# A change to a kernel

A Trainium2 kernel in raw Bass. Each change is traced through the code before it is run; then its result is given, and at the end why.

## The inputs

From the reference program:

~~~python
kernel_name = 'mk_seq_postln_d1_jaxref_r8_0fd8a5'
~~~

The reference program's inputs, by name, type and shape:

~~~text
L0_attn_x: float32 [32, 256, 128]
L0_attn_Ws: float32 [16, 128]
L0_attn_bs: float32 [16]
L0_attn_Wi: float32 [16, 128]
L0_attn_bi: float32 [16]
L0_attn_Wo: float32 [128, 16]
L0_attn_bo: float32 [128]
L0_attn_Wg: float32 [128, 128]
L0_attn_bg: float32 [128]
L0_attn_ln_w: float32 [128]
L0_attn_ln_b: float32 [128]
L0_attn_A: float32 [16, 16]
L0_ffn_gate_w: float32 [8, 128]
L0_ffn_gate_b: float32 [8]
L0_ffn_w1: float32 [8, 128, 176]
L0_ffn_b1: float32 [8, 176]
L0_ffn_w3: float32 [8, 128, 176]
L0_ffn_b3: float32 [8, 176]
L0_ffn_w2: float32 [8, 176, 128]
L0_ffn_b2: float32 [8, 128]
L0_ffn_sw1: float32 [128, 176]
L0_ffn_sb1: float32 [176]
L0_ffn_sw3: float32 [128, 176]
L0_ffn_sb3: float32 [176]
L0_ffn_sw2: float32 [176, 128]
L0_ffn_sb2: float32 [128]
~~~

## The kernel

This version passes the check below. Parts that the changes do not touch are left out, as marked.

~~~python
import concourse.bass as bass
from concourse import mybir
from contextlib import ExitStack
def rnn_gate_moe_block(nc, x, Ws, bs, Wi, bi, Wo, bo, Wg, bg, ln_w, ln_b, A,
                       gate_w, gate_b, w1, b1, w3, b3, w2, b2, sw1, sb1, sw3, sb3, sw2, sb2, out):
    fp32, bf16, int32 = mybir.dt.float32, mybir.dt.bfloat16, mybir.dt.int32
    ALU, ACT, AX = mybir.AluOpType, mybir.ActivationFunctionType, mybir.AxisListType
    B, S, D = x.shape
    N = A.shape[0]
    E, _, H = w1.shape
    P = 128
    STEPS = 16
    TOK = B * STEPS
    Q = TOK // P
    TILES = S // STEPS
    REST = H - P
    EPS = 1e-5
    FILLER, TAKEN = -2e30, -1e30
    ROUNDER = float(2 ** 23)
    CHUNKS = (8, 8)
    FIRST = [sum(CHUNKS[:c]) for c in range(len(CHUNKS))]
    LAST = [FIRST[c] + CHUNKS[c] - 1 for c in range(len(CHUNKS))]
    PAGE, HALF = 2 * P, 2
    PAGES = [(2 * TOK * t + E * (PAGE - 1)) // PAGE for t in CHUNKS]
    STRIDE = [TOK * t + PAGE for t in CHUNKS]
    ROW = D + 2
    DEST, GAIN = D, D + 1
    SLOTS_OUT = 2 * TOK * TILES
    W1A, W3A, WB, W2A, W2B, WIDE = 0, P, 2 * P, 3 * P, 4 * P, 5 * P
    BIAS = WB + REST
    REST3 = 64
    ONE, LARGE = 64, 64.0
    AT = dict(load=-56, in_stats=-44, in_rstd=-42, in_scale=-34, in_norm=-27, xnT=-19, xnT_out=-17, gate=-14, gate_out=-11, u=-5,
              ho=16, og=19, ogT=21, x1=23, mid_stats=24, mid_root0=25, mid_root1=26, mid_root2=27, mid_root3=28,
              mid_norm0=29, mid_norm1=30, second=32, x1T=32, x1T_out=34, logits=40, logits_out=42, shared=37)
    SOON = 11
    AT_SOON = dict(AT, og=18, ogT=19, x1=20, mid_stats=20, mid_root0=21, mid_root1=21, mid_root2=21, mid_root3=21, mid_norm0=22, mid_norm1=22,
                   second=23, x1T=23, x1T_out=24, logits=26, logits_out=27, shared=29)
    GROUPS = [(0, 1), (2, 3), (4, 5), (6,), (7,), (8, 9), (10, 11), (12, 13), (14,), (15,)]
    ROUTE = dict(top=43, tanh=44, exp=47, score=48, best=49, take=50, choose=51, rank=52, place=54, weigh=57, count=57, table=58, scatter=58)
    ROUTE_SOON = dict(top=28, tanh=29, exp=30, score=31, best=32, take=33, choose=33, rank=35, place=36, weigh=37, count=37, table=38, scatter=38)
    PAD_AT, PAGE_AT = (59, 50), (78, 56)
    LOOK, LOOK_DENSE = 6, 4
    NX, NW, NH, NY, NT, NE, NL, NG, NS, NP, NB = 10, 7, 3, 5, 5, 8, 5, 3, 8, 3, 4
    LATE, HELD_BACK = 6, 6
    STAGES = ("T", "xT", "w3a", "w1a", "wb", "t3a", "za", "t3b", "zb", "silu", "down", "down_too", "out", "send")
    SPARSE = dict(zip(STAGES, (0, 0, 1, 2, 3, 3, 4, 5, 6, 8, 10, 11, 13, 14)))
    MIXED = dict(zip(STAGES, (0, 1, 3, 3, 4, 4, 5, 5, 6, 7, 9, 9, 10, 11)))
    BEHIND = dict(zip(STAGES, (0, 0, 1, 1, 1, 1, 1, 2, 2, 2, 4, 4, 4, 5)))
    DENSE = dict(zip(STAGES, (0, 0, 1, 1, 1, 1, 1, 1, 1, 1, 3, 3, 3, 4)))
    def at(what, k):
        return STEPS * k + (AT_SOON if k >= SOON else AT)[what]
    def routed(what, b):
        k = GROUPS[b][-1]
        return STEPS * k + (ROUTE_SOON if k >= SOON else ROUTE)[what]
    def event(what, n, after=0):
        found = [k for k in range(TILES) if at(what, k) == n - after]
        return found[0] if found else None
    def group(what, n):
        found = [b for b in range(len(GROUPS)) if routed(what, b) == n]
        return found[0] if found else None
    def group_of(k):
        return next(b for b, tiles in enumerate(GROUPS) if k in tiles)
    def chunk_of(k):
        return max(c for c in range(len(CHUNKS)) if FIRST[c] <= k)
    def closes(b):
        return GROUPS[b][-1] in LAST
    def lay_out_units():
        start = {}
        for k in range(TILES - HELD_BACK):
            for g in range(2):
                start[at("shared", k) + 8 * g] = ("shared", k, g)
        j = 0
        for c in range(len(CHUNKS)):
            lo = STEPS * LAST[c] + PAGE_AT[c]
            if c + 1 < len(CHUNKS):
                hi = STEPS * LAST[c + 1] + PAGE_AT[c + 1]
                chain = [n for n in range(lo, STEPS * TILES) if n not in start]
                after = [n for n in range(max(lo, STEPS * TILES), hi) if n not in start]
                early = PAGES[c] - LATE
                for i in range(early):
                    start[chain[i * len(chain) // early]] = ("page", j, c)
                    j += 1
                units = [("page", j + i, c) for i in range(LATE)]
                units += [("shared", k, g) for k in range(TILES - HELD_BACK, TILES) for g in range(2)]
                for i, unit in enumerate(units):
                    start[after[i * len(after) // len(units)]] = unit
                j += LATE
            else:
                for n in range(lo, lo + PAGES[c]):
                    start[n] = ("page", j, c)
                    j += 1
        return [(n, *start[n]) for n in sorted(start)]
    UNITS = lay_out_units()
    UNIT_AT = {unit[0]: u for u, unit in enumerate(UNITS)}
    SHARED_UNIT = {unit[2:4]: u for u, unit in enumerate(UNITS) if unit[1] == "shared"}
    UNIT_OF_PAGE = {unit[2]: u for u, unit in enumerate(UNITS) if unit[1] == "page"}
    BASE_PAGE = [sum(PAGES[:c]) for c in range(len(CHUNKS))]
    HELD = [(at("x1T", k), at("x1T_out", k) + 1) for k in range(TILES)]
    HELD += [(routed("rank", b), routed("place", b)) for b in range(len(GROUPS))]
    HELD += [(routed("count", b), routed("table", b)) for b in range(len(GROUPS)) if closes(b)]
    def lay_out_stages():
        slots, pages = [], []
        for n, kind, *rest in UNITS:
            if n < STEPS * LAST[0] + PAGE_AT[0] - 1:
                pace = SPARSE
            elif n < STEPS * LAST[-1] + PAGE_AT[-1]:
                pace = MIXED if n < STEPS * TILES - 4 else BEHIND
            else:
                pace = DENSE
            slot = {what: n + pace[what] for what in STAGES}
            if kind == "page":
                step = pace["xT"] - pace["T"]
                if slots:
                    slot["T"] = max(slot["T"], slots[-1]["xT"])
                if rest[0] >= NP:
                    slot["T"] = max(slot["T"], pages[-NP]["wb"] + 1 - step)
                while any(a < slot["T"] + step and slot["T"] < b or a == slot["T"] for a, b in HELD):
                    slot["T"] += 1
                slot["xT"] = max(slot["xT"], slot["T"] + step)
            if slots:
                old = slots[-1]
                if kind == "shared":
                    slot["T"] = slot["xT"] = old["xT"]
                slot["w3a"] = max(slot["w3a"], old["t3a"], slot["xT"] + (kind == "page"))
                slot["w3a"] = max(slot["w3a"], at("x1T_out", rest[0]) + 1) if kind == "shared" else slot["w3a"]
                slot["w1a"] = max(slot["w1a"], old["za"], slot["w3a"])
                slot["wb"] = max(slot["wb"], old["zb"])
                slot["wb"] = max(slot["wb"], slot["w1a"])
                slot["t3a"] = max(slot["t3a"], slot["w3a"])
                slot["za"] = max(slot["za"], slot["t3a"], slot["w1a"], slots[-2]["silu"] if len(slots) > 1 else 0)
                slot["t3b"] = max(slot["t3b"], slot["wb"], slot["t3a"])
                slot["zb"] = max(slot["zb"], slot["t3b"], slot["za"])
                slot["silu"] = max(slot["silu"], slot["zb"], slots[-NH]["down_too"] if len(slots) >= NH else 0)
                slot["down"] = max(slot["down"], slot["silu"] + 1, old["out"])
                slot["down_too"] = max(slot["down_too"], slot["down"])
                slot["out"] = max(slot["out"], slot["down_too"])
                slot["send"] = max(slot["send"], slot["out"] + 1)
                for what in STAGES:
                    slot[what] = max(slot[what], old[what])
            slots.append(slot)
            if kind == "page":
                pages.append(slot)
        return slots
    SLOT = lay_out_stages()
    def stage(what, n):
        return [u for u, slot in enumerate(SLOT) if slot[what] == n]
    def units_at(n, *whats):
        return [u for u, slot in enumerate(SLOT) if any(slot[what] == n for what in whats)]
    def pages_at(what, n):
        return [(u, UNITS[u][2]) for u in stage(what, n) if UNITS[u][1] == "page"]
    def page_start(j):
        return UNITS[UNIT_OF_PAGE[j]][0]
    LOAD_AT = []
    for c in range(len(CHUNKS)):
        for j in range(BASE_PAGE[c], BASE_PAGE[c] + PAGES[c]):
            n = page_start(j) - (LOOK if c + 1 < len(CHUNKS) else LOOK_DENSE)
            if j >= NW:
                n = max(n, SLOT[UNIT_OF_PAGE[j - NW]]["down_too"])
            if j >= NX:
                n = max(n, SLOT[UNIT_OF_PAGE[j - NX]]["send"])
            LOAD_AT.append(max(n, LOAD_AT[-1]) if LOAD_AT else n)
    SUM_AT = {}
    for c in range(len(CHUNKS)):
        done = SLOT[UNIT_OF_PAGE[BASE_PAGE[c] + PAGES[c] - 1]]["send"] + 4
        for i in range(CHUNKS[c]):
            SUM_AT[FIRST[c] + i] = done + (4 * i if c + 1 < len(CHUNKS) else 3 * i)
    SUM_SLOT = {n: k for k, n in SUM_AT.items()}
    SUM_ORDER = sorted(SUM_AT, key=SUM_AT.get)
    TURN = {k: i for i, k in enumerate(SUM_ORDER)}
    def summed(n, after):
        return SUM_SLOT.get(n - after)
    BEGIN, END = -48, max(SUM_AT.values()) + 14
    def scatters(n):
        found = []
        for b, tiles in enumerate(GROUPS):
            first = routed("scatter", b)
            rate = 1 if len(tiles) > 1 and tiles[0] < SOON else 2
            if n >= first:
                found += [(b, i) for i in range(2 * Q * len(tiles)) if n == first + i // rate]
        return found
    xv = x.rearrange("b (k tq q) d -> k b tq (q d)", tq=STEPS // Q, q=Q)
    ov = out.rearrange("b (k tq q) d -> k b tq (q d)", tq=STEPS // Q, q=Q)
    with ExitStack() as ctx:
        def sb(name, shape, dt=fp32):
            return ctx.enter_context(nc.sbuf_tensor(name, shape, dt))
        def pb(name, shape=(P, TOK)):
            return ctx.enter_context(nc.psum_tensor(name, list(shape), fp32))
        def sem(name):
            return ctx.enter_context(nc.semaphore(name))
        xs = [nc.dram_tensor(f"xs{c}", (E * STRIDE[c] + PAGE, ROW), fp32).ap() for c in range(len(CHUNKS))]
        ys = nc.dram_tensor("ys", (SLOTS_OUT + PAGE, D), fp32).ap()
        packed = nc.dram_tensor("packed", (E, P, WIDE), fp32).ap()
        ident = sb("ident", [P, P])
        neghalf = sb("neghalf", [P, Q])
        primer = sb("primer", [P, Q])
        root_a, root_b = sb("root_a", [P, Q]), sb("root_b", [P, Q])
        tri_f, tri = sb("tri_f", [P, P]), sb("tri", [P, P], bf16)
        ones = sb("ones", [P, P], bf16)
        region_i = [sb(f"region_i{c}", [P, E], int32) for c in range(len(CHUNKS))]
        region = [sb(f"region{c}", [P, E], bf16) for c in range(len(CHUNKS))]
        lower = sb("lower", [1, E, E])
        at_i, at_f = sb("at_i", [1, max(PAGES)], int32), sb("at_f", [1, max(PAGES)])
        start_i, start_f = sb("start_i", [1, E], int32), [sb(f"start_f{c}", [1, E]) for c in range(len(CHUNKS))]
        pad = sb("pad", [P, HALF, ROW])
        xpT = [sb(f"xpT{i}", [D, PAGE]) for i in range(NP)]
        ws_t, wi_t, wsi_t = xpT[0][0:N, 0:D], xpT[0][0:N, D:2 * D], xpT[2][0:N, 0:D]
        wo_t = sb("wo_t", [D, N])
        vrow, vcol = xpT[2][0:32, D:2 * D], sb("vcol", [P, 32])
        brow = sb("brow", [4 * (E + 1), P])
        wg_t, gw_t, a_t = xpT[1][:, 0:D], xpT[1][0:E, D:2 * D], sb("a_t", [N, N])
        wsiT, woT, wgT, aT = sb("wsiT", [D, P]), sb("woT", [P, D]), sb("wgT", [D, D]), sb("aT", [P, P])
        gwT = sb("gwT", [D, E])
        bu, bgh = sb("bu", [N, 1]), sb("bgh", [D, 1])
        gb = sb("gb", [P, E])
        bgc, lnw, lnb = (vcol[:, i:i + 1] for i in range(3))
        bsc, bic = vcol[0:N, 3:4], vcol[0:N, 4:5]
        weights = sb("weights", [P, E + 1, WIDE])
        xt = [sb(f"xt{i}", [P, Q, D]) for i in range(NT)]
        xn = sb("xn", [P, Q, D])
        xnT = [sb(f"xnT{i}", [D, TOK]) for i in range(2)]
        gth = [sb(f"gth{i}", [D, TOK]) for i in range(NG)]
        hT = [sb(f"hT{i}", [P, TOK]) for i in range(2)]
        og = sb("og", [D, TOK])
        x1r = [sb(f"x1r{i}", [P, Q, D]) for i in range(2)]
        x1 = sb("x1", [P, NE * 2 * Q, ROW])
        x1T = [sb(f"x1T{i}", [D, TOK]) for i in range(NS)]
        yb = [sb(f"yb{k}", [P, Q, D]) for k in range(TILES)]
        NORMS = {"in": 2, "mid": 2, "out": 3}
        stats = {w: [sb(f"stats_{w}{i}", [P, Q, 6]) for i in range(NORMS[w])] for w in NORMS}
        mv = {w: [sb(f"mv_{w}{i}", [P, Q, 2]) for i in range(NORMS[w])] for w in NORMS}
        ve = {w: [sb(f"ve_{w}{i}", [P, Q]) for i in range(NORMS[w])] for w in NORMS}
        rstd = {w: [sb(f"rstd_{w}{i}", [P, Q]) for i in range(NORMS[w])] for w in NORMS}
        shift = {w: [sb(f"shift_{w}{i}", [P, Q]) for i in range(NORMS[w])] for w in NORMS}
        J = 2 * Q
        lg = [sb(f"lg{i}", [P, J, E]) for i in range(2)]
        row = {w: sb(f"row_{w}", [P, J]) for w in ("max", "sum", "inv")}
        ex8 = {w: sb(f"ex8_{w}", [P, J, E]) for w in ("ls", "th", "den", "rec", "r1", "r2", "ex", "sc", "wt")}
        bz, taken = sb("bz", [P, J, 2 * E]), sb("taken", [P, J, 2 * E])
# ... lines 240 to 252 left out
        end_f = sb("end_f", [1, E])
        page_expert = [sb(f"page_expert{c}", [1, PAGES[c]], int32) for c in range(len(CHUNKS))]
        page_first = [sb(f"page_first{c}", [1, PAGES[c]], int32) for c in range(len(CHUNKS))]
        page_end = [sb(f"page_end{c}", [1, E], int32) for c in range(len(CHUNKS))]
        xp = [sb(f"xp{i}", [P, HALF, ROW]) for i in range(NX)]
        wp = [sb(f"wp{i}", [P, WIDE]) for i in range(NW)]
# ... lines 259 to 267 left out
        pt, p1, p3, ph, py = pb("pt"), pb("p1"), pb("p3"), pb("ph"), pb("py")
# ... lines 269 to 288 left out
        dest_made, pad_made, pad_stored = sem("dest_made"), sem("pad_made"), sem("pad_stored")
        xs_scattered = [sem(f"xs_scattered{b}") for b in range(len(GROUPS))]
        xp_loaded, wp_loaded = [sem(f"xp_loaded{i}") for i in range(NX)], [sem(f"wp_loaded{i}") for i in range(NW)]
        xpT_ps, xpT_ready, w3_ps = sem("xpT_ps"), sem("xpT_ready"), sem("w3_ps")
# ... lines 293 to 300 left out
        def wait(eng, s, v):
            if v > 0:
                eng.wait_ge(s, v)
        def step_cols(t):
            tq, q = divmod(t, Q)
            return slice(q * P + tq, (q + 1) * P, STEPS // Q)
        def x1_rows(k, c):
            first = (k % NE) * 2 * Q + c * Q
            return x1[:, first:first + Q, 0:D]
        def scattered(b):
            return 16 * 2 * Q * len(GROUPS[b])
        TABLE, ROOT = 10, 10
        GUESS = float(0x5f3759df)
        def page_done(j):
            return 32 * (j // NY + 1)
        @block.sync
        def _(sp):
            def one_row(v):
                return v.rearrange("(a d) -> a d", a=1)
            def load_x(k):
                if k >= NT:
                    sp.wait_ge(v_ready, k - NT + 1)
                sp.dma_start(xt[k % NT][:, :, :].rearrange("p q d -> p (q d)"), xv[k]).then_inc(x_loaded[k % NT], 16)
# ... lines 324 to 346 left out
            def pads(c):
                sp.wait_ge(table_ready, c + 1)
                for e in range(E):
                    end = sp.value_load(page_end[c][0:1, e:e + 1], min_val=e * STRIDE[c], max_val=e * STRIDE[c] + TOK * CHUNKS[c])
                    sp.dma_start(xs[c][bass.ds(end, PAGE), :].rearrange("(p h) f -> p (h f)", h=HALF),
                                 pad[:, :, :].rearrange("p h f -> p (h f)")).then_inc(pad_stored, 16)
            def load_page(j, c):
                i = j - BASE_PAGE[c]
                if i == 0:
                    sp.wait_ge(pad_stored, 16 * (len(CHUNKS) + E * (c + 1)))
                    for b in range(group_of(FIRST[c]), group_of(LAST[c]) + 1):
                        sp.wait_ge(xs_scattered[b], scattered(b))
# ... lines 359 to 368 left out
                sp.dma_start(wp[j % NW][:, :], packed[bass.ds(expert, 1)].rearrange("a p f -> (a p) f")).then_inc(wp_loaded[j % NW], 16)
            loads = [(LOAD_AT[j], j, c) for c in range(len(CHUNKS)) for j in range(BASE_PAGE[c], BASE_PAGE[c] + PAGES[c])]
            firsts = {k: c for c, k in enumerate(FIRST)}
            for n in range(BEGIN, END):
# ... lines 373 to 375 left out
                if n == 14:
# ... lines 377 to 379 left out
                    sp.wait_ge(pad_made, 3)
                    for c in range(len(CHUNKS)):
                        sp.dma_start(xs[c][E * STRIDE[c]:E * STRIDE[c] + PAGE, :].rearrange("(p h) f -> p (h f)", h=HALF),
                                     pad[:, :, :].rearrange("p h f -> p (h f)")).then_inc(pad_stored, 16)
                for c in range(len(CHUNKS)):
                    if n == STEPS * LAST[c] + PAD_AT[c]:
                        pads(c)
# ... lines 387 to 405 left out
        def _(g):
# ... lines 407 to 412 left out
            def constants():
# ... lines 414 to 417 left out
                g.iota(pad[:, :, DEST].bitcast(int32), pattern=[[1, HALF]], base=SLOTS_OUT, channel_multiplier=HALF).then_inc(pad_made, 1)
                for c in range(len(CHUNKS)):
                    g.iota(region_i[c][:, :], pattern=[[STRIDE[c] // P, E]], base=0, channel_multiplier=0)
                g.iota(at_i[:, :], pattern=[[PAGE, max(PAGES)]], base=0, channel_multiplier=0)
# ... lines 422 to 429 left out
            def rsqrt(w, turn):
                i = turn % NORMS[w]
                g.wait_ge(ve_ready[w], turn + 1)
                wait(g, normed[w], turn - NORMS[w] + 1)
                g.tensor_tensor(out=rstd[w][i][:, :], in0=ve[w][i][:, :], in1=neghalf[:, :], op=ALU.pow).then_inc(pool_r[w], 1)
            def add_loaded(i):
                g.wait_ge(yl_loaded[i % NL], 16 * (i // NL + 1))
                wait(g, yo_ready, i - 1)
                g.tensor_tensor(out=ysum[i % 2][:, :, :], in0=yl[i % NL][:, :, 0, :], in1=yl[i % NL][:, :, 1, :],
                                op=ALU.add).then_inc(ysum_ready, 1)
            def scatter_in(b, i):
                t, rest = divmod(i, 2 * Q)
                c, q = divmod(rest, Q)
                k = GROUPS[b][t]
                if i == 0:
                    g.wait_ge(gain_ready, b + 1)
                    g.wait_ge(dest_made, GROUPS[b][-1] + 1)
                    g.wait_ge(second_copied, 16 * (GROUPS[b][-1] + 1))
                r = (k % NE) * 2 * Q + c * Q + q
                g.indirect_dma_start(out=xs[chunk_of(k)][:, :],
                                     out_offset=bass.IndirectOffsetOnAxis(ap=place_i[b % NB][:, c, t * Q + q:t * Q + q + 1], axis=0),
                                     in_=x1[:, r, :], in_offset=None).then_inc(xs_scattered[b], 16)
            def scatter_out(j):
                g.wait_ge(evacuated, UNIT_OF_PAGE[j] + 1)
                for h in range(HALF):
                    g.indirect_dma_start(out=ys[:, :],
                                         out_offset=bass.IndirectOffsetOnAxis(ap=xp[j % NX][:, h, DEST:DEST + 1].bitcast(int32), axis=0),
                                         in_=yp[j % NY][:, h, :], in_offset=None,
                                         bounds_check=SLOTS_OUT - 1, oob_is_err=False).then_inc(y_scattered[j % NY], 16)
# ... lines 459 to 482 left out
        def _(act):
# ... lines 484 to 488 left out
            def normalize(w, turn, src, dst, groups):
                i = turn % NORMS[w]
                act.wait_ge(shift_ready[w], turn + 1)
                for q in groups:
                    ins = nc.scalar.activation(dst[:, q, :], src[:, q, :], ACT.Identity, scale=rstd[w][i][:, q:q + 1],
                                               bias=shift[w][i][:, q:q + 1])
                if groups[-1] == Q - 1:
                    ins.then_inc(normed[w], 1)
            def bias_of(u, col, height, base=0):
                if UNITS[u][1] == "shared":
                    return weights[base:base + height, E, BIAS + col:BIAS + col + 1]
                return wp[UNITS[u][2] % NW][base:base + height, BIAS + col:BIAS + col + 1]
            def third_a(u):
                wait(act, za_ready, u - 1)
                act.wait_ge(w3_ps, u + 1)
                nc.scalar.activation(t3a[u % 2][:, :], p3[:, 0:PAGE], ACT.Identity, bias=bias_of(u, 1, P)).then_inc(t3a_ready, 1)
            def third_b(u):
                wait(act, zb_ready, u - 1)
                act.wait_ge(wb_ps, u + 1)
                nc.scalar.activation(t3b[u % 2][:, :], ph[REST3:REST3 + REST, 0:PAGE], ACT.Identity,
                                     bias=bias_of(u, 3, REST, REST3)).then_inc(t3b_ready, 1)
            def silu(u):
                wait(act, down_ps, u - NH + 1)
                act.wait_ge(za_ready, u + 1)
                act.wait_ge(zb_ready, u + 1)
                nc.scalar.activation(hid[u % NH][:, :], z[u % 2][:, :], ACT.Silu).then_inc(hid_ready, 1)
            for n in range(BEGIN, END):
# ... lines 516 to 552 left out
                if b is not None:
                    act.wait_ge(route_step, 22 * b + 2)
                    j = Q * len(GROUPS[b])
                    nc.scalar.activation(ex8["th"][:, 0:j, :], ex8["ls"][:, 0:j, :], ACT.Tanh, scale=0.125).then_inc(th_ready, 1)
                for u, j in pages_at("xT", n):
# ... lines 558 to 581 left out
        def _(v):
            count_of = [0]
            def link(ins):
                count_of[0] += 1
                ins.then_inc(setup_dve, 1)
                v.wait_ge(setup_dve, count_of[0])
# ... lines 588 to 596 left out
            def state_weights():
                v.wait_ge(state_weights_loaded, 16 * 4)
                link(tt(out=wsi_t[:, :], in0=ws_t[:, :], in1=wi_t[:, :], op=ALU.add))
                v.wait_ge(setup_tr, 1)
                t = p1
                link(nc.vector.tensor_copy(vcol[:, :], t[:, 320:352]))
                tt(out=bu[:, :], in0=bsc, in1=bic, op=ALU.add)
                nc.vector.tensor_scalar(out=bgh[:, :], in0=bgc, scalar1=0.5, scalar2=None, op0=ALU.mult)
                nc.vector.tensor_copy(wsiT[:, 0:N], t[:, 0:N])
                nc.vector.tensor_copy(wgT[:, :], t[:, 144:144 + D])
                nc.vector.tensor_copy(aT[0:N, 0:N], t[0:N, 272:272 + N]).then_inc(state_weights_ready, 1)
            def other_weights():
# ... lines 609 to 619 left out
                v.wait_ge(consts_set, 1)
                for c in range(len(CHUNKS)):
                    nc.vector.tensor_copy(region[c][:, :], region_i[c][:, :])
                    nc.vector.tensor_scalar(out=start_f[c][:, :], in0=start_i[:, :], scalar1=float(STRIDE[c]), scalar2=None, op0=ALU.mult)
                nc.vector.tensor_copy(tri[:, :], tri_f[:, :])
                nc.vector.tensor_copy(at_f[:, :], at_i[:, :]).then_inc(consts_ready, 1)
            def expert_biases():
                v.wait_ge(weights_loaded, 16 * 14)
                v.wait_ge(setup_tr, 3)
                nc.vector.tensor_scalar(out=weights[ONE:ONE + 1, :, W2B:W2B + D], in0=weights[ONE:ONE + 1, :, W2B:W2B + D],
                                        scalar1=1.0 / LARGE, scalar2=None, op0=ALU.mult)
                nc.vector.tensor_copy(weights[:, :, BIAS:BIAS + 4],
                                      ph[:, 0:4 * (E + 1)].rearrange("p (r e) -> p e r", r=4)).then_inc(biases_ready, 1)
# ... lines 633 to 652 left out
            def scale(w, turn):
                i = turn % NORMS[w]
                v.wait_ge(pool_r[w], turn + 1)
                wait(v, normed[w], turn - NORMS[w] + 1)
                nc.vector.scalar_tensor_tensor(out=shift[w][i][:, :], in0=mv[w][i][:, :, 0], scalar=-1.0,
                                               in1=rstd[w][i][:, :], op0=ALU.mult, op1=ALU.mult).then_inc(shift_ready[w], 1)
# ... lines 659 to 673 left out
            def columns(b):
                return Q * len(GROUPS[b])
            def across(t):
                return t.unsqueeze(2).to_broadcast([P, t.shape[1], E])
            def chained(b, step):
                if step:
                    v.wait_ge(route_step, 22 * b + step)
            def route_top(b):
                j = columns(b)
                v.wait_ge(lg_ready, GROUPS[b][-1] + 1)
                nc.vector.tensor_reduce(out=row["max"][:, 0:j], in_=lg[b % 2][:, 0:j, :], op=ALU.max, axis=AX.X).then_inc(route_step, 1)
                chained(b, 1)
                tt(out=ex8["ls"][:, 0:j, :], in0=lg[b % 2][:, 0:j, :], in1=across(row["max"][:, 0:j]), op=ALU.subtract).then_inc(route_step, 1)
# ... lines 687 to 713 left out
            def route_best(b):
                j = columns(b)
                chained(b, 11)
                for i in range(j):
                    ins = nc.vector.max(out=top[:, i, :], in_=bz[:, i, 0:E])
                ins.then_inc(route_step, 1)
                chained(b, 12)
                nc.vector.tensor_copy(best[:, 0:j, 0:2], top[:, 0:j, 0:2]).then_inc(route_step, 1)
            def route_take(b):
                j = columns(b)
                chained(b, 13)
                for i in range(j):
                    ins = nc.vector.match_replace(out=taken[:, i, :], in_to_replace=best[:, i, :], in_values=bz[:, i, :], imm_value=TAKEN)
                ins.then_inc(route_step, 1)
            def route_choose(b):
# ... lines 729 to 735 left out
                chained(b, 16)
                if GROUPS[b][0] in FIRST:
                    ins = nc.vector.tensor_copy(held[b % 2][:, :], new[:, :])
                else:
# ... lines 740 to 757 left out
            def route_weigh(b):
# ... lines 759 to 767 left out
                for c in range(2):
                    for t, k in enumerate(GROUPS[b]):
                        r = (k % NE) * 2 * Q + c * Q
                        ins = nc.vector.tensor_reduce(out=x1[:, r:r + Q, GAIN], in_=won[:, c, t * Q:(t + 1) * Q, :], op=ALU.add, axis=AX.X)
                ins.then_inc(gain_ready, 1)
            def table(c):
                def then(step):
                    v.wait_ge(table_step, TABLE * c + step)
# ... lines 776 to 807 left out
            def packed_of(u):
                return weights[:, E, :] if UNITS[u][1] == "shared" else wp[UNITS[u][2] % NW][:, :]
            def gate_a(u):
                wait(v, hid_ready, u - 1)
                v.wait_ge(t3a_ready, u + 1)
                v.wait_ge(w1_ps, u + 1)
                nc.vector.scalar_tensor_tensor(out=z[u % 2][:, 0:PAGE], in0=p1[:, 0:PAGE], scalar=packed_of(u)[:, BIAS:BIAS + 1],
                                               in1=t3a[u % 2][:, :], op0=ALU.add, op1=ALU.mult).then_inc(za_ready, 1)
            def gate_b(u):
                v.wait_ge(t3b_ready, u + 1)
                nc.vector.scalar_tensor_tensor(out=z[u % 2][0:REST, PAGE:2 * PAGE], in0=ph[0:REST, 0:PAGE],
                                               scalar=packed_of(u)[0:REST, BIAS + 2:BIAS + 3],
                                               in1=t3b[u % 2][:, :], op0=ALU.add, op1=ALU.mult).then_inc(zb_ready, 1)
# ... lines 821 to 834 left out
            for n in range(BEGIN, END):
# ... lines 836 to 884 left out
                if k is not None:
                    v.wait_ge(lg_ps, k + 1)
                    b = group_of(k)
                    t = GROUPS[b].index(k)
                    nc.vector.tensor_copy(lg[b % 2][:, t * Q:(t + 1) * Q, :],
                                          pm[:, 0:Q * E].rearrange("p (q e) -> p q e", q=Q)).then_inc(lg_ready, 1)
# ... lines 891 to 896 left out
                if b is not None and closes(b):
                    table(chunk_of(GROUPS[b][0]))
                for u in stage("out", n):
                    result(u)
# ... lines 901 to 925 left out
        def _(pe):
# ... lines 927 to 934 left out
            def other_weights():
                pe.wait_ge(out_weights_loaded, 16 * 3)
                nc.tensor.transpose(p3[0:N, 16:16 + D], wo_t[:, :], ident[:, :])
                nc.tensor.transpose(p3[:, 288:288 + E], gw_t[:, :], ident[0:E, 0:E]).then_inc(setup_tr, 1)
                pe.wait_ge(biases_loaded, 16 * 8)
                nc.tensor.transpose(ph[:, 0:4 * (E + 1)], brow[:, :], ident[0:4 * (E + 1), 0:4 * (E + 1)]).then_inc(setup_tr, 1)
            def four_transposes(bank, src, s):
                for q in range(Q):
                    ins = nc.tensor.transpose(bank[:, q * P:(q + 1) * P], src(q), ident[:, :])
                ins.then_inc(s, 1)
            def rank(b):
                c = chunk_of(GROUPS[b][0])
                groups = Q * len(GROUPS[b])
                pe.wait_ge(held_ready, b + 1)
                if b == 0:
# ... lines 950 to 953 left out
                nc.tensor.matmul(pt[:, 0:w], ones[:, :], region[c][:, :].unsqueeze(1).to_broadcast([P, groups, E]),
                                 start=False, stop=False, skip_group_check=True)
                if GROUPS[b][0] not in FIRST:
                    nc.tensor.matmul(pt[:, 0:w], ones[:, :], held[1 - b % 2][:, :].unsqueeze(1).to_broadcast([P, groups, E]),
                                     start=False, stop=False, skip_group_check=True)
# ... lines 959 to 962 left out
            def unit_of(u):
                kind, a, g = UNITS[u][1:4]
                if kind == "shared":
                    return weights[:, E, :], x1T[a % NS][:, g * PAGE:(g + 1) * PAGE]
                return wp[a % NW][:, :], xpT[a % NP][:, :]
            def up_w3(u):
                kind, a = UNITS[u][1:3]
                w, src = unit_of(u)
                if u == 0:
                    pe.wait_ge(biases_ready, 1)
                if kind == "shared":
                    pe.wait_ge(x1T_ready, a + 1)
                else:
                    pe.wait_ge(wp_loaded[a % NW], 16 * (a // NW + 1))
                    pe.wait_ge(xpT_ready, a + 1)
                wait(pe, t3a_ready, u)
                nc.tensor.matmul(p3[:, 0:PAGE], w[:, W3A:W3A + P], src, start=True, stop=True).then_inc(w3_ps, 1)
            def up_w1(u):
                w, src = unit_of(u)
                wait(pe, za_ready, u)
                nc.tensor.matmul(p1[:, 0:PAGE], w[:, W1A:W1A + P], src, start=True, stop=True).then_inc(w1_ps, 1)
            def up_rest(u):
                w, src = unit_of(u)
                wait(pe, zb_ready, u)
                nc.tensor.matmul(ph[:, 0:PAGE], w[:, WB:WB + P], src, start=True, stop=True).then_inc(wb_ps, 1)
            def down(u, h):
                w = unit_of(u)[0]
                wait(pe, evacuated, u)
                pe.wait_ge(hid_ready, u + 1)
                o = py[:, h * D:(h + 1) * D]
                nc.tensor.matmul(o, hid[u % NH][:, h * P:(h + 1) * P], w[:, W2A:W2A + D], start=True, stop=False)
                ins = nc.tensor.matmul(o, hid[u % NH][:, PAGE + h * P:PAGE + (h + 1) * P], w[:, W2B:W2B + D], start=False, stop=True)
                if h == HALF - 1:
                    ins.then_inc(down_ps, 1)
            def first_after(what, then, k):
                return sum(at(what, i) < at(then, k) for i in range(TILES))
            def transposer_free(n):
                wait(pe, x1T_ready, sum(at("x1T", k) < n for k in range(TILES)))
                wait(pe, place_ready, sum(routed("rank", b) < n for b in range(len(GROUPS))))
                counts = sum(routed("count", b) < n for b in range(len(GROUPS)) if closes(b))
                wait(pe, table_step, TABLE * (counts - 1) + 1)
                wait(pe, xpT_ready, sum(slot["T"] < n for slot, unit in zip(SLOT, UNITS) if unit[1] == "page"))
# ... lines 1005 to 1089 left out
_INS = ["x", "Ws", "bs", "Wi", "bi", "Wo", "bo", "Wg", "bg", "ln_w", "ln_b", "A"]
_FFN = ["gate_w", "gate_b", "w1", "b1", "w3", "b3", "w2", "b2", "sw1", "sb1", "sw3", "sb3", "sw2", "sb2"]
def kernel(**inputs):
# ... lines 1093 to 1098 left out
    for name in [f"L0_attn_{n}" for n in _INS] + [f"L0_ffn_{n}" for n in _FFN]:
        a = _np.ascontiguousarray(inputs[name])
        arrays[f"in_{name}"] = a
        args.append(nc.dram_tensor(f"in_{name}", a.shape, _mybir.dt.from_np(a.dtype), kind="ExternalInput").ap())
    shape = arrays["in_L0_attn_x"].shape
    args.append(nc.dram_tensor("out", shape, _mybir.dt.float32, kind="ExternalOutput").ap())
# ... lines 1105 to 1108 left out
~~~

## The check

Each version is built for the chip and then run in the instruction-level simulator with its race detector on. The run must end, and the outputs must be finite and agree with the reference within bounds. A version can fail by a data race, a semaphore race, a deadlock, NaN or inf, wrong values, a read of memory that it has not written, or a refusal by the build. The simulator fills memory that was never written with NaN and refuses most reads of bytes that still belong to an earlier tile. The race detector takes semaphore waits and drains, with what follows from them, as order. Queue order serves between TensorE's matmuls and transposes, except in the row-tile case below; on another engine it does not order a compute instruction's write after an earlier compute instruction's read, whatever the distance. It also counts as data races, when nothing orders them, two engines on one PSUM bank and 32-partition quadrant, reads included; two matmuls from different row tiles of one tiling mode into one bank and quadrant; and two Pool instructions in which different Q7 cores both read or both write the same 16 partitions, the cores being counted from each operand's start partition. A wait on an engine's compute instruction covers its earlier compute instructions. Most reads of SBUF or PSUM bytes last written under another tensor's name are refused, padding included.

## Change 1, to the kernel above

~~~diff
--- before.py
+++ after.py
@@ -17,7 +17,7 @@
     EPS = 1e-5
     FILLER, TAKEN = -2e30, -1e30
     ROUNDER = float(2 ** 23)
-    CHUNKS = (8, 8)
+    CHUNKS = (6, 10)
     FIRST = [sum(CHUNKS[:c]) for c in range(len(CHUNKS))]
     LAST = [FIRST[c] + CHUNKS[c] - 1 for c in range(len(CHUNKS))]
     PAGE, HALF = 2 * P, 2
@@ -33,10 +33,10 @@
     AT = dict(load=-56, in_stats=-44, in_rstd=-42, in_scale=-34, in_norm=-27, xnT=-19, xnT_out=-17, gate=-14, gate_out=-11, u=-5,
               ho=16, og=19, ogT=21, x1=23, mid_stats=24, mid_root0=25, mid_root1=26, mid_root2=27, mid_root3=28,
               mid_norm0=29, mid_norm1=30, second=32, x1T=32, x1T_out=34, logits=40, logits_out=42, shared=37)
-    SOON = 11
+    SOON = 9
     AT_SOON = dict(AT, og=18, ogT=19, x1=20, mid_stats=20, mid_root0=21, mid_root1=21, mid_root2=21, mid_root3=21, mid_norm0=22, mid_norm1=22,
                    second=23, x1T=23, x1T_out=24, logits=26, logits_out=27, shared=29)
-    GROUPS = [(0, 1), (2, 3), (4, 5), (6,), (7,), (8, 9), (10, 11), (12, 13), (14,), (15,)]
+    GROUPS = [(0, 1), (2, 3), (4,), (5,), (6, 7), (8, 9), (10, 11), (12, 13), (14,), (15,)]
     ROUTE = dict(top=43, tanh=44, exp=47, score=48, best=49, take=50, choose=51, rank=52, place=54, weigh=57, count=57, table=58, scatter=58)
     ROUTE_SOON = dict(top=28, tanh=29, exp=30, score=31, best=32, take=33, choose=33, rank=35, place=36, weigh=37, count=37, table=38, scatter=38)
     PAD_AT, PAGE_AT = (59, 50), (78, 56)
~~~

### Trace

1. The hunks, in order.
   - `CHUNKS` (8, 8) → (6, 10): alters `FIRST`, `LAST`, `PAGES`, `STRIDE`, the shapes of `xs`, `page_expert`, `page_first` and `at_i`, the `region` values, and the times of the pads and pages.
   - `SOON` 11 → 9: moves tiles 9 and 10 to `AT_SOON`, and the group ending at 9 to `ROUTE_SOON`. It touches `at`, `routed`, `scatters` and `lay_out_units`.
   - `GROUPS`: tiles 4 and 5 become single groups and 6, 7 become a pair. It touches `lg`, `held`, `place_i` and `xs_scattered`, still ten groups.

2. Sizes. `x1T[a % NS][:, g * PAGE:(g + 1) * PAGE]` with two values of g gives TOK = 512, Q = 4, and 16 tiles fill `yb`. With E = 8 (the eight-wide `nc.vector.max` and `match_replace` suggest it), PAGES = (6144+2040)//256 = 31 and (10240+2040)//256 = 47. The old pair was 39 and 39, so the sum stays 78. `at_i` and `at_f` grow by 8 words each, which is negligible.

3. Is `region` still exact in bf16? STRIDE is 3328 and 5376, and divided by 128 gives 26 and 42. The largest entries are 182 and 42·7 = 294. Above 256 bf16 steps by 2, and 294 is even. `held` counts at most 10·4 = 40 per partition. Exact.

4. Do the groups match the chunks? FIRST = [0, 6] and LAST = [5, 15]. `closes` holds for (5,) and (15,); `GROUPS[b][0] in FIRST` holds for (0, 1) and (6, 7). No group straddles a chunk, and `load_page` waits for groups 0 to 3, then 4 to 9.

5. Does the mixed group (8, 9) route before its logits? `logits_out` falls at 128+42 = 170 and 144+27 = 171, and `top` at 144+28 = 172. Group (6, 7) holds `pt` over rank 164 to place 166; x1T of tile 9 starts at 167. These do not overlap.

6. Scatter times: (6, 7) issues 16 DMAs from 170 to 185, (8, 9) from 182 to 197 at rate 1. `x1` slot 6 is reused by tile 14 at about 244. `place_i` has four slots, so groups 4 and 5 use 0 and 1. No clash.

7. The unit layout runs `for k in range(TILES - HELD_BACK)`, so k = 0 to 9, with `start[at("shared", k) + 8 * g] = ("shared", k, g)`.
   - k = 0: 37 and 45. k = 7: 149 and 157.
   - k = 8 (below SOON): 128+37 = 165 and 173.
   - k = 9 (now at SOON): 144+29 = 173 and 181.
   
   Do two units share key 173? Yes. `start[173]` first gets ("shared", 8, 1) and is then replaced by ("shared", 9, 0). With SOON = 11 tile 9 had 181 and 189, so no keys met.

8. Is the lost unit restored? `units +=` adds back only `range(TILES - HELD_BACK, TILES)`, tiles 10 to 15. The pages of chunk 0 take the steps `if n not in start`. `UNITS` therefore has 31 shared units, and (8, 1) is in neither `UNITS` nor `SHARED_UNIT`.

9. Does the pipeline hang over it? `up_w3`, `gate_a`, `silu` and `down` count by u, the index in the shortened list, so the printed counts stay consistent. `lay_out_stages` also works from the list. No missing increment appears there.

10. What does it leave undone? The shared expert over the second half of tile 8 is never computed: no matmul reads `x1T[0][:, 256:512]` for it. `yb{k}`, one buffer per tile, has no printed writer; `result` is left out. If `result` is the writer of a shared unit's rows, `yb8[:, 2:4, :]` is never written, and the sum for tile 8 takes in the simulator's NaN fill. If `yb` is seeded elsewhere, finite wrong values follow. A left-out lookup of `SHARED_UNIT[(8, 1)]` would instead stop the build; slot reuse by k − NS only reaches tile 7.

11. Remaining places. Pads of chunk 0 start at 80+59 = 139, after table at 138. Its pages start at 158; 25 go into `chain` and 6 are late. The chunk-1 table comes at 278, pads at 290, pages from 296. `load_page` and `table` are partly left out; the printed waits are satisfiable.

12. Weighing. The certain fault is the dictionary collision at 173, which holds on every schedule and drops half a tile of the shared expert. A pass would need that half not to matter, which the output rules out. The likeliest first symptom is NaN from the unwritten rows of `yb8` spreading through the final normalization; a report as a never-written read, a build error, or finite wrong values are the alternatives that the unseen lines leave open.

Verdict before the run: it produces NaN or inf (chance of passing: 4 in 100).

### Result

The version read memory that it had not written, or went out of bounds.

~~~text
RuntimeError: Attempt to read data for sbuf tensor yb8 (id: 74) accessed memory that's partially uninitialized
~~~

## Trying a fix

Step 7 found it: `SOON = 9` puts the keys of ("shared", 8, 1) and ("shared", 9, 0) both at 173 in `start`. The `yb8` that the message names is tile 8's buffer, likely lacking that half. The repair must give the second unit a free key.

~~~diff
--- before.py
+++ after.py
@@ -70,5 +70,8 @@
         for k in range(TILES - HELD_BACK):
             for g in range(2):
-                start[at("shared", k) + 8 * g] = ("shared", k, g)
+                n = at("shared", k) + 8 * g
+                while n in start:
+                    n += 1
+                start[n] = ("shared", k, g)
         j = 0
         for c in range(len(CHUNKS)):
~~~

Unit (8, 1) keeps step 173 and (9, 0) moves to 174, before (9, 1) at 181, so all 32 shared units exist and stay in tile order. Pages avoid both keys, and `lay_out_stages` takes later stages as maxima, so adjacent starts are tolerated. The risk is a second fault that the missing data hid: a left-out wait that depends on the old chunk timing, or a race around the earlier pages. The patch itself adds no space. Chance of passing: 77 in 100.

The patched version passed the check.

The run confirms that a free key for the displaced unit is enough to pass; the patched version was not run on a chip. The patch cures the fault: all 32 shared units are scheduled again. It keeps the whole change and gives up the exact start step of unit (9, 0), 174 in place of 173; some pages of chunk 0 start a step later too. Raising `shared=29` in `AT_SOON` to 30 would also part the two keys (174 against 173), but that was not run. The link from the lost unit to `yb8` rests on left-out lines, as "likely" says.

## Why change 1 failed

A Python dictionary keeps only the last value stored under a key, so a schedule keyed by time loses a unit without an error when two share a step. Before the change the switch lay at tile 11, and this loop ends at tile 9, so every shared unit in it took its time from `AT`. Those times are 16 apart per tile and 8 apart within one, so they could not meet.

A chip would be harmed too (not run): the code never schedules that half, so its output lacks it whatever bytes the buffer holds.

The trace in hindsight. The trace's cause was right, but its forecast put the wrong symptom first. Steps 7 and 8 decided it, and both hold.

Step 12 is false in "The likeliest first symptom is NaN": the simulator refused the read of yb8 itself. The same outcome stood in that step only as an alternative.

Step 10 rested on the left-out `result` and guessed at the writer. The message settles that yb8 is left partly unwritten and that no lookup stopped the build. Its "takes in the simulator's NaN fill" is false for the same reason as step 12: the read was refused.

To carry over. When a change moves the tile at which a schedule switches between two timing tables, compute the keys on both sides of the switch wherever work is stored in a dictionary by time, since an equal key silently drops a unit.
